# A change to a kernel

A Trainium2 kernel in Tile. Each change is traced through the code before it is run; then its result is given, and at the end why.

## The inputs

From the reference program:

~~~python
kernel_name = 'mk_conv_seq_d4_conv_nchw512_0ebaa5'
~~~

The reference program's inputs, by name, type and shape:

~~~text
x: float32 [8, 512, 32, 32]
L0_conv_gn_scale: float32 [512]
L0_conv_gn_bias: float32 [512]
L0_conv_qkv_w: float32 [1536, 512]
L0_conv_qkv_b: float32 [1536]
L0_conv_proj_w: float32 [512, 512]
L0_conv_proj_b: float32 [512]
L0_conv_inl_w: float32 [512, 512]
L0_conv_inl_b: float32 [512]
L1_conv_Wq: float32 [64, 512]
L1_conv_bq: float32 [64]
L1_conv_Wk: float32 [64, 512]
L1_conv_bk: float32 [64]
L1_conv_Wv: float32 [512, 512]
L1_conv_bv: float32 [512]
L2_conv_bias: float32 [512]
L2_conv_up_filter: float32 [12]
L2_conv_down_filter: float32 [12]
L3_conv_router_w: float32 [8, 512]
L3_conv_router_b: float32 [8]
L3_conv_w1: float32 [8, 128, 512, 1, 1]
L3_conv_w2: float32 [8, 128, 128, 3, 3]
L3_conv_w3: float32 [8, 512, 128, 1, 1]
L3_conv_g1: float32 [128]
L3_conv_b1: float32 [128]
L3_conv_m1: float32 [128]
L3_conv_v1: float32 [128]
L3_conv_g2: float32 [128]
L3_conv_b2: float32 [128]
L3_conv_m2: float32 [128]
L3_conv_v2: float32 [128]
L3_conv_g3: float32 [512]
L3_conv_b3: float32 [512]
L3_conv_m3: float32 [512]
L3_conv_v3: float32 [512]
~~~

## The kernel

This version passes the check below. Parts that the changes do not touch are left out, as marked.

~~~python
from contextlib import ExitStack, nullcontext
import concourse.bass as bass
import concourse.tile as tile
from concourse import mybir
from concourse.bass import ts
from concourse.masks import make_identity
from concourse._compat import with_exitstack
F32 = mybir.dt.float32
BF16 = mybir.dt.bfloat16
AF = mybir.ActivationFunctionType
ALU = mybir.AluOpType
AX = mybir.AxisListType
PSUM = bass.MemoryType.PSUM
DRAM = bass.MemoryType.DRAM
P = 128
B, C, H, W = 8, 512, 32, 32
S = H * W
CC = C // P
SC = S // P
HALF = 512
NH = 8
HD = C // NH
NE = 8
# ... lines 24 to 26 left out
QR = C // 2
WX = 2 * C + 9 * P
WU = 2 * C + 12 * P
NR = P // NE
NL = W // NE
WE = NE * WX
# ... lines 33 to 41 left out
def tile_sequence(ctx: ExitStack, tc: tile.TileContext, a: dict, out: bass.AP, shifted: bool):
    nc = tc.nc
    run = "s" if shifted else "u"
    const = ctx.enter_context(tc.tile_pool(name=f"const_{run}", bufs=1))
    big = ctx.enter_context(tc.tile_pool(name=f"big_{run}", bufs=7))
    work = ctx.enter_context(tc.tile_pool(name=f"work_{run}", bufs=2))
    small = ctx.enter_context(tc.tile_pool(name=f"small_{run}", bufs=4))
    spill = ctx.enter_context(tc.tile_pool(name=f"spill_{run}", bufs=1, space=DRAM))
    ps_sc = ctx.enter_context(tc.tile_pool(name=f"ps_sc_{run}", bufs=2, space=PSUM))
    ps_tp = ctx.enter_context(tc.tile_pool(name=f"ps_tp_{run}", bufs=2, space=PSUM))
    ps_mm = ctx.enter_context(tc.tile_pool(name=f"ps_mm_{run}", bufs=2, space=PSUM))
    def big_tile(name, shape):
        return big.tile(shape, F32, tag="big", name=name)
    def bank(pool=None, name="mm"):
        pool = pool or ps_mm
        return pool.tile([P, HALF], F32, tag="bank", name=name)
    def tmp(name, n=HALF):
        if n == HALF:
            return work.tile([P, n], F32, tag="half", name=name, bufs=4)
        return work.tile([P, n], F32, tag="tmp", name=name, bufs=6)
    def sums(name):
        return work.tile([P, S], F32, tag="sums", name=name, bufs=2)
# ... lines 64 to 100 left out
    def layer2_constants():
        both = big_tile("setup", [P, 2, S])
        setup, apart = both[:, 0, :], both[:, 1, :]
# ... lines 104 to 119 left out
        at_up_h = count("up_h", [[-2, W]], 5, 1)
# ... lines 121 to 128 left out
        def placed(name, idx, taps):
            n = idx.shape[1]
            t = scratch(f"placed_{name}", n)
            at = apart[:, 0 : n * NTAP].rearrange("p (n k) -> p n k", k=NTAP)
# ... lines 133 to 136 left out
            nc.vector.tensor_tensor(at, at, wide[1], ALU.mult)
            nc.vector.tensor_reduce(t, at, AX.X, ALU.add)
            return t
        def turned(name, op, t):
            rows, n = op.shape[1], t.shape[1]
# ... lines 142 to 146 left out
            ps = bank(ps_tp, f"turned_{name}")
            nc.tensor.transpose(ps[:, 0:rows], wide[0:rows, :], ident[0:rows, 0:rows])
            nc.vector.tensor_copy(op, ps[:, 0:rows])
        yield
        t = placed("up_h", at_up_h, taps_up)
        yield
        turned("up_h", up_h, t)
        yield
        t = placed("up_v", at_up_v, taps_up)
        yield
        turned("up_v", up_v, t)
        yield
        t = placed("dn_h", at_dn_h, taps_dn)
        yield
        turned("dn_h", dn_h, t)
        yield
        nc.vector.tensor_scalar_mul(dn_v, placed("dn_v", at_dn_v, taps_dn), SQRT2)
        yield
    across = [
        spill.tile([UP * H, QR], F32, name=f"across_{run}_{e}", tag=f"across_{e}") for e in range(2)
    ]
    back = [
        spill.tile([UP * H, QR], F32, name=f"back_{run}_{e}", tag=f"back_{e}") for e in range(2)
# ... lines 170 to 174 left out
    pooled = const.tile([P, CC, B], F32, name="pooled")
    router_w = const.tile([P, CC, NE], F32, name="router_w")
    router_b = const.tile([P, NE], F32, name="router_b")
    rw = const.tile([P, B, NE], F32, name="rw")
    blend = {
        "early": const.tile([P, B, NL], F32, name="blend_early"),
        "last": const.tile([P, 2, NR], F32, name="blend_last"),
    }
    nc.gpsimd.memset(blend["last"], 0.0)
    nc.gpsimd.memset(blend["early"], 0.0)
    here = {"last": ident.rearrange("p (g e) -> p g e", e=NE)}
    folded = const.tile([P, NL, NE], F32, name="folded")
    nc.vector.tensor_reduce(
        folded.rearrange("p l e -> p (l e)"), ident.rearrange("p (r k) -> p k r", k=W),
        AX.X, ALU.add,
    )
    here["early"] = folded
    mixed = {
        "early": spill.tile([P, WE], F32, name=f"mixed_{run}", tag="mixed"),
        "last": spill.tile([NR, WE], F32, name=f"mixed_last_{run}", tag="mixed_last"),
    }
    def mixed_of(b):
        if b == EARLY:
            return [(slice(0, P), mixed["last"].rearrange("g (p c) -> (g p) c", c=WX))]
        rows = [mixed["early"][W * r + NL * b : W * r + NL * b + NL, :] for r in range(4)]
        return [
            (slice(W * r, W * r + W), row.rearrange("g (p c) -> (g p) c", c=WX))
            for r, row in enumerate(rows)
        ]
    class Router:
        def __init__(self, first, n):
            self.images, self.n = slice(first, first + n), n
            self.name = f"{first}_{n}"
        def sums(self):
            n = self.n
            t = tmp(f"parts_{self.name}")[:, 0 : n * CC * NE]
            parts = t.rearrange("p (b c e) -> p b c e", b=n, c=CC)
            means = pooled[:, :, self.images].rearrange("p c b -> p b c")
            for c in range(CC):
                nc.vector.tensor_tensor(
                    parts[:, :, c, :], means[:, :, c].unsqueeze(2).to_broadcast([P, n, NE]),
                    router_w[:, c, :].unsqueeze(1).to_broadcast([P, n, NE]), ALU.mult,
                )
            nc.vector.tensor_add(parts[:, :, 0:2, :], parts[:, :, 0:2, :], parts[:, :, 2:4, :])
            self.parts = parts[:, :, 0, :]
            nc.vector.tensor_add(self.parts, self.parts, parts[:, :, 1, :])
        def logits(self):
            n, rw_b = self.n, rw[:, self.images, :]
            ps = ps_sc.tile([P, S], F32, tag="scores", name=f"router_{self.name}")
            nc.tensor.matmul(ps[:, 0 : n * NE], ones, self.parts, start=True, stop=True)
            for b in range(n):
                nc.vector.scalar_tensor_tensor(
                    rw_b[:, b, :], ps[:, ts(b, NE)], 1.0 / S, router_b, ALU.mult, ALU.add
# ... lines 228 to 233 left out
        def operator(self, which):
            for _ in self.operators(which):
                pass
        def operators(self, which):
            mask, to = here[which], blend[which]
            n = mask.shape[1]
            for b in range(self.n):
                t = tmp(f"here_{self.name}_{b}")[:, 0 : n * NE]
                t = t.rearrange("p (g e) -> p g e", e=NE)
                gate = rw[:, self.images, :][:, b, :].unsqueeze(1).to_broadcast([P, n, NE])
                nc.vector.tensor_tensor(t, mask, gate, ALU.mult)
                nc.vector.tensor_reduce(to[:, b, :], t, AX.X, ALU.add)
                yield
    PIECES = WE // HALF
    PER = -(-PIECES // 4)
    def counts(t):
        return [max(0, min(2, PER - 2 * t, PIECES - PER * c - 2 * t)) for c in range(4)]
    def load_experts(name, t):
        tile = big_tile(f"{name}_{t}", [P, 4, 2 * HALF])
        for c, n in enumerate(counts(t)):
            if n > 0:
                at = (PER * c + 2 * t) * HALF
                nc.sync.dma_start(tile[:, c, 0 : n * HALF], a["experts"][:, at : at + n * HALF])
        return tile
    def blend_early():
        op = blend["early"].rearrange("p b l -> p (b l)")
# ... lines 260 to 296 stand in the diff
        def load(t):
            tiles[t] = load_experts("last_experts", t)
        n_tiles = -(-PER // 2)
        load(0)
        yield
        for t in range(n_tiles):
            if t + 1 < n_tiles:
                load(t + 1)
            counted = counts(t)
            dst = tmp(f"mix_last_{t}", S)
            for i in range(2):
                if not counted[0] > i:
                    continue
                ps = bank(ps_tp, f"mix_last_{t}_{i}")
                last = 0
                for c in range(4):
                    if counted[c] > i:
                        nc.tensor.matmul(
                            ps[W * c : W * c + W, :], op, tiles[t][:, c, ts(i, HALF)],
                            start=True, stop=True,
                        )
                        last = W * c + W
                nc.scalar.copy(dst[0:last, ts(i, HALF)], ps[0:last, :])
                if i == counted[0] - 1:
                    for c in range(4):
                        n = counted[c] * HALF
                        at = (PER * c + 2 * t) * HALF
                        if n:
                            nc.sync.dma_start(
                                mixed["last"][:, at : at + n], dst[W * c : W * c + NR, 0:n]
                            )
                yield
    spilled = [spill.tile([C, S], F32, name=f"spill_{run}_{b}", tag=f"spill_{b}") for b in range(B)]
    def row_shifts(name, q, k, dst):
        neg_max = small.tile([P, SC], F32, tag="neg_max", name=f"neg_max_{name}")
        for ic in range(SC):
            ps = ps_sc.tile([P, S], F32, tag="scores", name=f"rows_{name}_{ic}")
# ... lines 334 to 338 left out
        ps = ps_sc.tile([P, S], F32, tag="scores", name=f"shift_{name}")
# ... lines 340 to 343 left out
    def scores_T(ps, k, q, shift):
        for r in range(2):
            nc.tensor.matmul(ps[r], k[r], q[r], start=True, stop=(shift is None))
        if shift is not None:
# ... lines 348 to 351 left out
    def channel_stats(b, x):
        stats = small.tile([P, CC, 2, 6], F32, tag="stats", bufs=1, name=f"stats_{b}")
        mv = small.tile([P, CC, 2], F32, tag="mv", bufs=2, name=f"mv_{b}")
        for cc in range(CC):
# ... lines 356 to 358 left out
            yield mv
# ... lines 360 to 369 left out
    def norm_factors(b, mv, made):
        mean_c, var_c = mv[:, :, 0], mv[:, :, 1]
        ps = ps_sc.tile([P, S], F32, tag="scores", name=f"gn_mean_{b}")
# ... lines 373 to 379 left out
        yield
        ps = ps_sc.tile([P, S], F32, tag="scores", name=f"gn_var_{b}")
        nc.tensor.matmul(ps[:, 0:CC], group_mean, dev, start=True, stop=True)
        mul = small.tile([P, CC], F32, tag="gmul", bufs=2, name=f"gmul_{b}")
        nc.scalar.activation(mul, ps[:, 0:CC], AF.Sqrt, bias=eps)
        nc.vector.reciprocal(mul, mul)
        nc.vector.tensor_mul(mul, mul, gn_scale)
        add = small.tile([P, CC], F32, tag="gadd", bufs=2, name=f"gadd_{b}")
        nc.vector.tensor_mul(add, mean, mul)
        nc.vector.tensor_sub(add, gn_bias, add)
        made.extend((mul, add))
        yield
    def group_norm(x, mul, add, eng):
        for cc in range(CC):
            at, by = x[:, cc, :], (mul[:, cc : cc + 1], add[:, cc : cc + 1])
            if eng is nc.vector:
                eng.tensor_scalar(at, at, *by, ALU.mult, ALU.add)
# ... lines 397 to 404 left out
    stored = {
        key: spill.tile([P, len(PARTS), 2, QR], F32, name=f"stored_{run}_{key}", tag=f"w_{key}")
        for key in ("q", "k", "v", "inl", "proj", "v1")
    }
    def weight(key, b):
        if not b:
            return weight_sums(key, *weight_quarters(key, tmp(f"raw_{key}", S)))
        t = wpool.tile([P, len(PARTS), 2, QR], F32, tag="w", name=f"w_{key}_{b}", bufs=3)
        nc.sync.dma_start(t, stored[key])
        return t
    def weight_quarters(key, raw):
        t = wpool.tile([P, len(PARTS), 2, QR], F32, tag="w", name=f"w_{key}_0", bufs=3)
        src = a["qkv_wT"][:, "qkv".index(key) * C :] if key in "qkv" else a[key + "_wT"]
        raw = raw.rearrange("p (a cc o) -> p a cc o", a=2, o=QR)
        a21, a22 = raw[:, 0], raw[:, 1]
        for dst, i, j in ((t[:, 0], 0, 0), (t[:, 1], 0, 1), (a21, 1, 0), (a22, 1, 1)):
            nc.sync.dma_start(
                dst, src[j * QR : j * QR + QR, i * QR : i * QR + QR].rearrange(
# ... lines 423 to 426 left out
    def weight_sums(key, t, a21, a22, held=None):
        if held is not None:
            for i in (3, 5, 2):
                nc.gpsimd.tensor_copy(t[:, i, 0, 0:1], held)
# ... lines 431 to 434 left out
        nc.gpsimd.tensor_scalar(t[:, 2], a22, -1.0, None, ALU.mult)
        nc.gpsimd.dma_start(stored[key], t)
        return t
    def first_sums(t, a21, a22, held):
        nc.vector.tensor_copy(t[:, 3, 0, 0:1], held)
# ... lines 440 to 450 left out
        at = ((0, 1), (7, 2), (6, 3), (5, 4))
# ... lines 452 to 455 left out
        operands = ((b12, b11), (b22, t[0][cc]), (b22, b12), (t[1][cc], b21))
# ... lines 457 to 463 left out
    def product(name, wt, src, sums_of, made, rows=False, within=None):
        banks = {"A": [bank(name=f"{name}_A{u}") for u in range(2)]}
        for key in "XY":
            two = ps_sc.tile([P, S], F32, tag="scores", name=f"{name}_{key}")
            banks[key] = [two[:, ts(u, HALF)] for u in range(2)]
        b11, b21, b22 = src[:, 0:2, 0:HALF], src[:, 2:4, 0:HALF], src[:, 2:4, HALF:S]
        order = (
            ("P1", "A", "A11", b11), ("C11", "A", "A12", b21), ("U2", "X", "S2", 1),
            ("U3", "X", "S3", 2), ("C22", "Y", "S1", 0), ("C21", "X", "-A22", 3),
            ("C12", "Y", "S4", b22),
        )
        for what, key, part, data in order:
            part = wt[:, PARTS.index(part)]
            if isinstance(data, int):
                data = sums_of[data]
            else:
                data = [data[:, cc] for cc in range(2)]
            opens = what in ("P1", "U2", "C22")
            steps = [(u, s, cc) for u in range(2) for s in range(2 if rows else 1) for cc in range(2)]
            if within is not None and what == "U2":
                steps.sort(key=lambda step: step[2])
            for u, s, cc in steps:
                ps = banks[key][u]
                if rows:
                    at = (2 * u + s) * P
                    dst, lhs, rhs = ps[:, ts(s, QR)], data[cc][:, at : at + P], part[:, cc]
                else:
                    dst, lhs, rhs = ps, part[:, cc, ts(u, P)], data[cc]
                nc.tensor.matmul(
                    dst, lhs, rhs, start=(opens and s == 0 and cc == 0),
                    stop=(cc == 1 and s == rows), skip_group_check=True,
                )
                if within is not None and what == "P1" and (u, cc) == (0, 1):
                    within()
            for u in range(2):
                made(what, u, banks[key][u])
            yield
    def all_of(gen):
        for _ in gen:
            pass
# ... lines 504 to 511 left out
    def in_turn(name, wt, src, sums_of, made, rows=False, two_pools=False):
        opened = 0
        terms = {
            "P1": ("A11", src[:, 0:2, 0:HALF]), "C11": ("A12", src[:, 2:4, 0:HALF]),
            "U2": ("S2", 1), "U3": ("S3", 2), "C22": ("S1", 0), "C21": ("-A22", 3),
            "C12": ("S4", src[:, 2:4, HALF:S]),
        }
        alternate = ("P1", "U2", "C11", "U3", "C22", "C21", "C12")
        opens = {"P1": "A", "U2": "X", "C22": "Y"}
        runs = {"P1": "A", "C11": "A", "U2": "X", "U3": "X", "C21": "X", "C22": "Y", "C12": "Y"}
        for u in range(2):
            banks = {}
            for what in alternate:
                part, data = terms[what]
                part = wt[:, PARTS.index(part)]
                if isinstance(data, int):
                    data = sums_of[data]
                else:
                    data = [data[:, cc] for cc in range(2)]
                if what in opens:
                    pool = (ps_mm, ps_tp)[opened % 2] if two_pools else ps_mm
                    opened += 1
                    banks[opens[what]] = bank(pool, f"{name}_{opens[what]}{u}")
                ps = banks[runs[what]]
                for s in range(2 if rows else 1):
                    for cc in range(2):
                        if rows:
                            at = (2 * u + s) * P
                            dst, lhs, rhs = ps[:, ts(s, QR)], data[cc][:, at : at + P], part[:, cc]
                        else:
                            dst, lhs, rhs = ps, part[:, cc, ts(u, P)], data[cc]
                        nc.tensor.matmul(
                            dst, lhs, rhs, start=(what in opens and s == 0 and cc == 0),
                            stop=(cc == 1 and s == rows), skip_group_check=True,
                        )
                made(what, u, ps)
                yield
    def channels(name, dst, bias, apart=False):
        keep = {}
        def made(what, u, ps):
            lo, hi = bias[:, u : u + 1], bias[:, u + 2 : u + 3]
            first, second = slice(0, HALF), slice(HALF, S)
# ... lines 554 to 561 left out
            else:
                at, add, term = {
# ... lines 564 to 569 left out
    def positions(name, dst, row=None, apart=False):
        keep = {}
        def made(what, u, ps):
# ... lines 573 to 584 left out
            second = first if row is None else two(keep["P1+"][u])
# ... lines 586 to 598 left out
            else:
                to, term = {
# ... lines 601 to 634 left out
    def residual(name, x):
        keep = {}
        def made(what, u, ps):
            x11, x12 = x[:, u, 0:HALF], x[:, u, HALF:S]
            x21, x22 = x[:, u + 2, 0:HALF], x[:, u + 2, HALF:S]
            lo, hi = proj_b[:, u : u + 1], proj_b[:, u + 2 : u + 3]
            if what == "P1":
                if u == 0:
                    keep["P1"] = pair_tmp(f"{name}_P1")
                nc.scalar.copy(keep["P1"][u], ps)
                return
            dst, add = {
                "C11": (x11, lo), "U2": (x12, lo), "U3": (x22, hi), "C21": (x21, hi),
                "C22": (x22, None), "C12": (x12, None),
            }[what]
            if add is None:
                nc.vector.tensor_add(dst, ps, dst)
            else:
                nc.vector.scalar_tensor_tensor(dst, ps, add, dst, ALU.add, ALU.add)
            t = keep["P1"][u]
            if what == "U2":
                nc.vector.tensor_add(x12, x12, t)
            elif what == "U3":
                lower = x[:, u + 2, :].rearrange("p (h n) -> p h n", h=2)
                nc.vector.tensor_add(
                    lower, lower, t.unsqueeze(1).to_broadcast([P, 2, HALF])
                )
        return made
# ... lines 663 to 676 left out
    def early_exp(b):
        early = small.tile([P, 1], F32, tag="early", bufs=1, name=f"early_{b}")
        tc.keep_in_program_order(nc.scalar.activation(early, eps, AF.Exp))
    def first_qkv(h, w):
# ... lines 681 to 690 left out
        q, parts = queries(0, h, t, w)
# ... lines 692 to 694 left out
        k, parts = keys(0, h, t, w)
        for _ in range(2):
# ... lines 697 to 700 left out
        v, parts = values(0, h, t, w)
# ... lines 702 to 712 left out
    def layer0(b, q, k, v, w):
        hf = big_tile(f"hf_{b}", [P, CC, S])
        rows = [slice(HD * r, HD * r + HD) for r in range(2)]
# ... lines 716 to 727 left out
        def scores(t):
            g, jc = divmod(t, SC)
            oc, sh = groups[g]
            apart = t == 1
# ... lines 732 to 734 left out
                pair = ps_sc.tile([P, S], F32, tag="scores", name=f"scores_{b}_{t}")
# ... lines 736 to 768 left out
            elif jc == SC - 1:
                nc.vector.scalar_tensor_tensor(
                    accs[g], accs[g], 1.0, e, ALU.mult, ALU.add,
                    accum_out=seen_sums[:, b, g : g + 1],
                )
        def weighted(t):
            g, jc = divmod(t, SC)
            oc, sh = groups[g]
            e = exps.pop(t)
            if jc == 0:
                pool = (ps_mm, ps_tp)[g % 2]
                avs[g] = [bank(pool, f"av_{b}_{g}_{r}") for r in range(2)]
            for r in range(2):
                for c in range(2):
                    nc.tensor.matmul(
                        avs[g][r][rows[c]], v[rows[r], jc, ts(2 * oc + c, HD)],
                        e[rows[r], ts(c, HALF)],
                        start=(jc == 0), stop=(jc == SC - 1),
                    )
            if jc == SC - 1:
                part = tmp(f"part_{b}_{g}", HALF)
                nc.scalar.copy(part, avs[g][0])
                nc.vector.tensor_add(hf[:, oc, ts(sh, HALF)], avs[g][1], part)
        def totalled(g):
            acc, ps = accs.pop(g), avs.pop(g)[0]
            for r in range(2):
                nc.tensor.matmul(
                    ps[rows[r]], ones[:, 0:HD], acc[:, ts(r, HALF)], start=True, stop=True
                )
            totals[g] = ps
            copies[g] = tmp(f"inv_{b}_{g}", HALF)
        def inverse(g, part):
            at = ts(part, QR)
            nc.vector.reciprocal(copies[g][:, at], totals[g][:, at])
        def scaled(g):
            oc, sh = groups[g]
            dst = hf[:, oc, ts(sh, HALF)]
# ... lines 806 to 821 left out
        def totalled_pair(g):
            ps = avs.pop(g)[0]
            del avs[g - 1]
            for r in range(2):
                for j, which in enumerate((g - 1, g)):
                    part = slice(HD * j + W * r, HD * j + W * r + W)
                    nc.tensor.matmul(
                        ps[part], ones[:, 0:W], accs[which][:, ts(r, HALF)], start=True, stop=True
# ... lines 830 to 832 left out
            copies[g] = tmp(f"inv_{b}_{g}", HALF)
        def widened(g):
            for j, which in enumerate((g - 1, g)):
                t = wide_inv[which] = tmp(f"wide_inv_{b}_{which}", HALF)
                for r in range(2):
                    src = copies[g][HD * j + W * r : HD * j + W * r + W, :]
                    for at in (HD * r, HD * r + W):
                        nc.sync.dma_start(t[at : at + W, :], src)
        def scaled_by(g):
            oc, sh = groups[g]
            dst = hf[:, oc, ts(sh, HALF)]
# ... lines 844 to 858 left out
        with tc.manual_schedule(engines={engines.PE, engines.DVE, engines.Activation}):
            router = iter(early_router() if b + 1 == B else ())
            for i in range(steps + lag):
                if i < steps:
                    scores(i)
                if i > 2:
                    next(router, None)
# ... lines 866 to 874 left out
            def last_total():
                quarter_sum(t_hf, hf, 0, (0, 1))
                for at in range(3):
                    closing(last_g, at)
                quarter_sum(t_hf, hf, 1, (0, 1))
                quarter_sum(t_hf, hf, 0, (2, 3))
                quarter_sum(t_hf, hf, 1, (2, 3))
            inner = product(
                name, w["inl"], hf, t_hf, inner_step(name, hf), within=last_total
            )
            for _ in range(2):
                next(inner)
            copied(last_g)
        x = load_x(b)
        operators = layer2_constants() if b == 0 else iter(())
        next(operators, None)
        mixing = iter(())
        if b + 1 == B:
            mixing = blend_early()
            next(mixing)
        all_of(inner)
        for it in (1, 2):
            t = quarter_sums(f"hf_{b}_{it}", hf)
            name = f"inl_{b}_{it}"
            parts = product(name, w["inl"], hf, t, inner_step(name, hf))
# ... lines 900 to 913 stand in the diff
            w["k"] = weight("k", b + 1)
        return x
    def layer1(b, x, w, x_next):
        qk = big_tile(f"qk1_{b}", [P, S + HALF])
        q, k = qk[:, 0:S], qk[:, S : S + HALF].rearrange("d (p j) -> d p j", j=P)
        rows = [slice(HD * r, HD * r + HD) for r in range(2)]
        t_x = quarter_sums(f"x_{b}", x)
        v = big_tile(f"v1_{b}", [P, SC, C])
        values = product(f"v1_{b}", w["v1"], x, t_x, positions(f"v1_{b}", v), rows=True)
        next(values)
        for sh in range(2):
            ps = bank(ps_tp, name=f"qk1_{b}_{sh}")
            project(ps, w["qk1"], 0, x, sh)
            keys = ps[HD:P, :].rearrange("d (p r j) -> d p r j", r=2, j=P)
            for r in range(2):
                dst = k[rows[r], 2 * sh : 2 * sh + 2, :]
                if r == 0:
                    nc.vector.tensor_scalar_add(q[rows[r], ts(sh, HALF)], ps[0:HD, :], qk1_b[0:HD, :])
                    nc.vector.tensor_scalar_add(dst, keys[:, :, r, :], qk1_b[HD:P, :])
                else:
                    nc.scalar.activation(
                        q[rows[r], ts(sh, HALF)], ps[0:HD, :], AF.Identity, bias=qk1_b[0:HD, :]
# ... lines 936 to 940 left out
        if shifted:
            shift = big_tile(f"shift_{b}", [P, S])
            row_shifts(
                f"{b}", [q[rows[r], :] for r in range(2)],
                [qk[rows[r], S : S + HALF] for r in range(2)],
# ... lines 946 to 950 left out
        def scores(t):
            sh, p = divmod(t, SC // 2)
            at = ts(sh, HALF)
            pool = (ps_tp, ps_mm)[t % 2]
            ps = [bank(pool, f"scores1_{b}_{t}_{r}") for r in range(2)]
            scores_T(
                ps, [k[rows[r], p, :] for r in range(2)], [q[rows[r], at] for r in range(2)],
# ... lines 958 to 968 left out
        def totals(sh):
# ... lines 970 to 972 left out
            ps = bank(ps_tp, f"total1_{b}_{sh}")
# ... lines 974 to 977 left out
            at = slice(4 * sh, 4 * sh + 4)
# ... lines 979 to 981 left out
        for _ in range(2):
            next(values)
        for first in range(0, SC, 2):
            for t in (first, first + 1):
                scores(t)
            next(values)
        all_of(values)
        if b + 1 < B:
# ... lines 990 to 993 left out
        for ic in range(SC):
            ps = bank(ps_tp, f"xT_{b}_{ic}")
# ... lines 996 to 1000 left out
        return (eT, v, inv, y), mv if b + 1 < B else None
    def weighted_rows(b, eT, v, inv, y):
        a11, a12, a21, a22 = (eT[i][:, 4 * j : 4 * j + 4, :] for i in range(2) for j in range(2))
        b11, b12, b21, b22 = (
            v[:, 4 * j : 4 * j + 4, ts(k, QR)] for j in range(2) for k in range(2)
# ... lines 1006 to 1010 left out
        def by_two(op, dst, one, two):
            for h in range(2):
                j = slice(2 * h, 2 * h + 2)
                op(dst[:, j], one[:, j], two[:, j])
        add, sub = nc.vector.tensor_add, nc.vector.tensor_sub
        banks = {}
        opens = {"P1": ("A", ps_mm), "U2": ("X", ps_tp), "C22": ("Y", ps_mm)}
        keep = {what: pair_tmp(f"av1_{b}_{what}") for what in ("P1", "U2", "U3")}
        def scaled(src, ic, col):
            for i in range(2):
                dst = y[:, ic + i, ts(col, QR)]
                nc.vector.scalar_tensor_tensor(
                    dst, src[:, ts(i, QR)], inv[:, ic + i : ic + i + 1], dst, ALU.mult, ALU.add
                )
        def made(what, u, ps):
            p1, u2, u3 = (keep[key][u] for key in ("P1", "U2", "U3"))
            if what == "P1":
                nc.scalar.copy(p1, ps)
            elif what == "C11":
                scaled(ps, 2 * u, 0)
            elif what == "U2":
                add(u2, ps, p1)
            elif what == "U3":
                add(u3, ps, p1)
            else:
                t, half, col = {"C12": (u2, 0, 1), "C22": (u3, 1, 1), "C21": (p1, 1, 0)}[what]
                add(t, ps, t)
                scaled(t, 4 * half + 2 * u, col)
        by_two(add, s1, a21, a22)
# ... lines 1040 to 1048 left out
        ):
            for u in range(2):
                if what in opens:
                    banks[key, u] = bank(opens[what][1], f"av1_{b}_{key}{u}")
                ps = banks[key, u]
                for s in range(2):
                    for j in range(4):
                        at = (2 * u + s) * P
                        nc.tensor.matmul(
                            ps[:, ts(s, QR)], left[:, j, at : at + P], right[:, j, :],
# ... lines 1059 to 1062 left out
                yield what, u
# ... lines 1064 to 1066 left out
    class Layer2:
        def __init__(self, b):
            self.b = b
            self.turned, self.back, self.fine = [None] * 2, [None] * 2, {}
            self.coarse = [None] * 2
        def wide(self, e, m, y, copy):
            b, at = self.b, ts(e, QR)
            pairs = [
                ps_sc.tile([P, S], F32, tag="scores", name=f"wide_{b}_{e}_{m}_{i}") for i in range(2)
            ]
            for h in range(2):
                ic = 4 * m + 2 * h
                for r in range(4):
                    part = slice(W * r, W * r + W)
                    nc.tensor.matmul(
                        pairs[r // 2][HD * h : HD * h + HD, ts(r % 2, HALF)], up_h[part, :],
                        y[part, ic : ic + 2, at],
                        start=True, stop=True,
                    )
            dst = across[e].rearrange("(c h k) n -> h c (k n)", h=2, k=16)
            for r in range(0, 4, 2):
                t = tmp(f"wide_{b}_{e}_{m}_{r}", S)
                copy[r // 2](t, pairs[r // 2])
                first = (8 * m + 2 * r) * QR
                for h in range(2):
                    nc.sync.dma_start(dst[h, :, first : first + S], t[HD * h : HD * h + HD, :])
        def turn(self, e):
            t = self.turned[e] = big_tile(f"turned_{self.b}_{e}", [P, 16, QR])
# ... lines 1095 to 1101 stand in the diff
            ]
            for s in range(2):
                for g in range(4):
                    part = slice(W * g, W * g + W)
                    first = 4 * i + 2 * s
                    nc.tensor.matmul(
                        pairs[g // 2][HD * s : HD * s + HD, ts(g % 2, HALF)], up_v[part, :],
                        self.turned[e][part, first : first + 2, :], start=True, stop=True,
                    )
# ... lines 1111 to 1119 stand in the diff
            sent = sums(f"sent_{self.b}_{n}")
            banks = [bank(ps_tp, f"dn_{self.b}_{n}_{s}") for s in range(2)]
            for g in range(4):
                for s in range(2):
                    part = slice(HD * s, HD * s + HD)
                    nc.tensor.matmul(
                        banks[s][W * g : W * g + W, :], dn_v[part, :],
                        fine[g // 2][part, ts(g % 2, HALF)], start=True, stop=True,
                    )
            for s in range(2):
                copy = nc.vector.tensor_copy if s and i % 2 else nc.scalar.copy
                copy(sent[:, ts(s, HALF)], banks[s])
            dst = back[e].rearrange("(r g j) n -> g r (j n)", g=4, j=16)
            for g in range(4):
                nc.sync.dma_start(
                    dst[g, :, ts(i, S)], sent[W * g : W * g + W, :]
                )
        def turn_back(self, e):
            t = self.back[e] = big_tile(f"back_{self.b}_{e}", [P, 16, QR])
# ... lines 1139 to 1141 left out
        def narrow(self, e, i):
            if i == 0:
                banks = [bank(ps_tp, f"narrow_{self.b}_{e}_{i}_{r}") for r in range(2)]
            else:
                pair = ps_sc.tile([P, S], F32, tag="scores", name=f"narrow_{self.b}_{e}_{i}")
                banks = [pair[:, ts(r, HALF)] for r in range(2)]
            if i == 0:
                self.coarse[e] = []
            t = tmp(f"narrow_{self.b}_{e}_{i}", S)
            self.coarse[e].append(t.rearrange("p (r i n) -> p r i n", r=2, i=2))
            for q in range(4):
                for r in range(2):
                    part = slice(HD * r, HD * r + HD)
                    first = 8 * i + q
                    nc.tensor.matmul(
                        banks[r][W * q : W * q + W, :], dn_h[part, :],
                        self.back[e][part, first : first + 5 : 4, :], start=True, stop=True,
                    )
            if i == 0:
                for r in range(2):
                    nc.vector.tensor_copy(t[:, ts(r, HALF)], banks[r])
            else:
                nc.vector.tensor_copy(t, pair)
        def channels(self, e, c, z=None):
            b, cc = self.b, 2 * e + c
            ps = ps_sc.tile([P, S], F32, tag="scores", name=f"zT_{b}_{cc}")
            for r in range(2):
                for i in range(2):
                    for k in range(2):
                        ic = 4 * r + 2 * i + k
                        nc.tensor.transpose(
                            ps[:, ts(ic, P)], self.coarse[e][i][:, r, k, ts(c, P)], ident
                        )
            t = tmp(f"z_{b}_{cc}", S) if z is None else z[:, cc, :]
# ... lines 1176 to 1195 stand in the diff
    def between(b, eT, v, inv, y, x, mv, w):
        two = Layer2(b)
        act = nc.scalar.copy
        with tc.manual_schedule(engines=hand):
            made = []
            factors = norm_factors(b + 1, mv, made)
            for what, u in weighted_rows(b, eT, v, inv, y):
                if (what, u) in (("P1", 1), ("U2", 0)):
                    next(factors)
                elif (what, u) == ("U2", 1):
                    if b == 0:
                        batch_norms()
# ... lines 1208 to 1218 left out
            q, parts = queries(b + 1, x, t, w)
            next(parts)
# ... lines 1221 to 1223 left out
            next(parts)
            two.wide(1, 0, y, (act, act))
            two.turn(1)
            all_of(parts)
            k, parts = keys(b + 1, x, t, w)
            v, value_parts = None, None
            def fill():
                nonlocal v, value_parts
                if next(parts, parts) is parts:
                    if v is None:
                        v, value_parts = values(b + 1, x, t, w)
                    next(value_parts)
            two.fine_passes(fill)
            for e in range(2):
                two.narrow(e, 0)
                two.narrow(e, 1)
                for _ in range(2):
                    next(value_parts)
                two.channels(e, 0)
                two.channels(e, 1)
                for _ in range(4 - 2 * e):
                    next(value_parts)
            all_of(value_parts)
            for key in ("inl", "proj", "v1"):
                w[key] = weight(key, b + 1)
        return q, k, v
    def last_across(b, chain, eT, v, inv, y):
        two = Layer2(b)
        act, dve = nc.scalar.copy, nc.vector.tensor_copy
        with tc.manual_schedule(engines=hand):
            zs[0] = load_z(0)
            for i in range(2):
                wts[i] = load_weights(i)
            for what, u in weighted_rows(b, eT, v, inv, y):
                if (what, u) == ("U3", 1):
                    two.wide(0, 0, y, (act, act))
                elif (what, u) == ("C22", 0):
                    two.wide(0, 1, y, (act, act))
                    two.turn(0)
            zs[1] = load_z(1)
            two.wide(1, 1, y, (act, dve))
# ... lines 1265 to 1270 stand in the diff
        def fill():
            nonlocal done
            next(chain, None)
# ... lines 1274 to 1280 stand in the diff
            for e in range(2):
                two.narrow(e, 0)
                two.narrow(e, 1)
                loads(e)
                for _ in range(2):
                    next(chain, None)
                two.channels(e, 0, z)
                two.channels(e, 1, z)
                for _ in range(4 - 2 * e):
                    next(chain, None)
            all_of(chain)
        return z
# ... lines 1293 to 1298 left out
    with tc.tile_pool(name=f"weights_{run}", bufs=1) as wpool:
        w = {}
        held = {"q": weight_quarters("q", tmp("raw_q", S))}
        raw = big_tile("raw_kv", [P, 2, S])
        for i, key in enumerate("kv"):
            held[key] = weight_quarters(key, raw[:, i, :])
        w["qk1"] = wpool.tile([P, CC, P], F32, name="w_qk1")
        for i, key in enumerate(("q1_wT", "k1_wT")):
# ... lines 1307 to 1314 left out
        for b in range(B):
            x = layer0(b, q, k, v, w)
            if b + 1 < B:
                x_next = load_x(b + 1)
            state, mv = layer1(b, x, w, x_next)
            if b + 1 < B:
                q, k, v = between(b, *state, x_next, mv, w)
            else:
                last = state
    pool3 = ctx.enter_context(tc.tile_pool(name=f"layer3_{run}", bufs=2))
    rim = pool3.tile([P, H + 2, W + 2], F32, bufs=1, name="rim")
    nc.gpsimd.memset(rim, 0.0)
    def load_weights(b):
        wt = pool3.tile([P, WU], F32, tag="weights", bufs=3, name=f"weights_{b}")
        u = wt[:, C : C + 12 * P].rearrange("p (y s o) -> p y s o", y=3, s=4)
        for dst, first, last in (
            (wt[:, 0:C], 0, C),
            (u[:, :, 0:3, :], C, C + 9 * P),
            (wt[:, C + 12 * P :], C + 9 * P, WX),
        ):
            for part, src in mixed_of(b):
                src = src[:, first:last]
                if first == C:
                    src = src.rearrange("p (y s o) -> p y s o", y=3, s=3)
                nc.sync.dma_start(dst[part], src)
        return wt
# ... lines 1341 to 1352 stand in the diff
        count = small.tile([P, 1], F32, tag="count", name="count")
        nc.vector.tensor_reduce(count, within, AX.X, ALU.add)
        columns = seen_sums.rearrange("p b g -> p (b g)")
        nc.vector.tensor_scalar(columns, columns, BOUND, None, ALU.is_le)
        count0 = small.tile([P, 1], F32, tag="count0", name="count0")
        nc.vector.tensor_reduce(count0, columns, AX.X, ALU.add)
        nc.vector.tensor_add(count, count, count0)
        return count
    def within_bound(count):
        ps = bank(ps_tp, "within")
        nc.tensor.matmul(ps[0:1, 0:1], count, ones[:, 0:1], start=True, stop=True)
        redo = small.tile([P, 1], mybir.dt.int32, tag="redo", name="redo")
        nc.vector.tensor_scalar(redo[0:1, :], ps[0:1, 0:1], P * (HALF + B * 2 * NG) - 0.5, None, ALU.is_lt)
        return redo
    def c1(b, g):
        ps = bank(ps_tp, name=f"c1_{b}_{g}")
        project(ps, wts[b][:, 0:C].rearrange("p (cc o) -> p cc o", o=P), 0, zs[b], g)
        inner_rim(b, g, ps)
    def inner_rim(b, g, ps):
        nc.scalar.activation(
            rim[:, 1 + 16 * g : 17 + 16 * g, 1 : W + 1],
            ps.rearrange("p (h w) -> p h w", w=W),
            AF.Relu, bias=bn[0][1], scale=bn[0][0],
        )
    def spread(b):
        d = [rim[:, :, k : k + W - 1 : 2] for k in range(4)]
        t = pool3.tile([P, 4, (H + 2) * W // 2], F32, tag="spread", bufs=1, name=f"spread_{b}")
        to = [t[:, i, :].rearrange("p (h w) -> p h w", w=W // 2) for i in range(4)]
        nc.vector.tensor_add(to[1], d[1], d[2])
        nc.vector.tensor_sub(to[3], d[3], d[1])
        nc.vector.tensor_sub(to[2], d[2], d[1])
        nc.vector.tensor_sub(to[0], d[0], d[2])
# ... lines 1385 to 1393 left out
    def c3(b, h2):
        z = zs[b]
        banks = []
        for oc in range(CC):
            if oc == 2:
                banks.append([bank(ps_tp, f"c3_{b}_{oc}_{i}") for i in range(2)])
            else:
                pair = ps_sc.tile([P, S], F32, tag="scores", name=f"c3_{b}_{oc}")
                banks.append([pair[:, ts(i, HALF)] for i in range(2)])
                banks[oc].append(pair)
        def multiply(oc, i, part=0, parts=1):
            at, n = C + 12 * P + oc * P, HALF // parts
            nc.tensor.matmul(
                banks[oc][i][:, ts(part, n)], wts[b][:, at : at + P],
                h2[:, ts(i, HALF)][:, ts(part, n)], start=True, stop=True,
            )
        def finish(oc, part=0, parts=1):
            scale, bias = bn[2][0][:, oc : oc + 1], bn[2][1][:, oc : oc + 1]
            n = S // parts
            dst = z[:, oc, ts(part, n)]
            apart = dst.rearrange("p (n i) -> p i n", i=2)
            if oc == 2:
                for i in (1, 0):
                    nc.vector.scalar_tensor_tensor(
                        apart[:, i], banks[oc][i], scale, apart[:, i], ALU.mult, ALU.add
                    )
            else:
                pair = banks[oc][2].rearrange("p (i n) -> p i n", i=2)
                nc.vector.scalar_tensor_tensor(
                    apart, pair[:, :, ts(part, n // 2)], scale, apart, ALU.mult, ALU.add
# ... lines 1424 to 1432 left out
        for oc in (2, 3):
            parts = 2 if b + 1 == B and oc == 3 else 1
            for part in range(parts):
                for i in (1, 0):
                    multiply(oc, i, part, parts)
                finish(oc, part, parts)
    def first(b, g):
        ps = bank(name=f"c1_{b}_{g}")
        src = wts[b][:, 0:C].rearrange("p (cc o) -> p cc o", o=P)
        for cc in range(CC):
# ... lines 1443 to 1445 left out
            if cc == 1:
                yield
# ... lines 1448 to 1450 left out
        yield
    def second(b):
        main, odd = (bank(name=f"c2_{b}_{i}") for i in range(2))
        one, two = tmp(f"one_{b}"), tmp(f"two_{b}")
        h2 = tmp(f"h2_{b}", S)
        c2(b, main, 1, True, False)
        nc.scalar.copy(one, main)
        yield
        c2(b, odd, 3, True, True)
        yield
        c2(b, main, 2, False, False)
        nc.scalar.copy(two, main)
        nc.vector.scalar_tensor_tensor(one, one, 2.0, two, ALU.mult, ALU.subtract)
        nc.vector.tensor_add(one, odd, one)
        yield
        nc.scalar.activation(h2[:, ts(1, HALF)], one, AF.Relu, bias=bn[1][1], scale=bn[1][0])
        c2(b, main, 0, False, True)
        nc.scalar.activation(h2[:, ts(0, HALF)], main, AF.Relu, bias=bn[1][1], scale=bn[1][0])
        transform_weights(b + 1)
        yield
        def closed(oc):
            dst = zs[b][:, oc, :]
            nc.scalar.activation(dst, dst, AF.Relu, bias=bn[2][1][:, oc : oc + 1])
            nc.sync.dma_start(out[b, ts(oc, P), :], dst)
        for oc in range(CC):
            scale = bn[2][0][:, oc : oc + 1]
            apart = zs[b][:, oc, :].rearrange("p (n i) -> p i n", i=2)
            at = C + 12 * P + oc * P
            for i in (1, 0):
                ps = bank(name=f"c3_{b}_{oc}_{i}")
                nc.tensor.matmul(
                    ps, wts[b][:, at : at + P], h2[:, ts(i, HALF)], start=True, stop=True
                )
                nc.vector.scalar_tensor_tensor(
                    apart[:, i], ps, scale, apart[:, i], ALU.mult, ALU.add
                )
            if oc:
                closed(oc - 1)
            yield
        closed(CC - 1)
    LEAN = 2
    def lean_images():
        transform_weights(0)
        yield from first(0, 0)
# ... lines 1495 to 1501 left out
    chain = lean_images()
    two = last_across(B - 1, chain, *last)
    mixing = blend_last()
# ... lines 1505 to 1565 left out
def _layout(inp):
# ... lines 1567 to 1597 left out
    experts = np.concatenate([w1, w2, w3], axis=2).reshape(NR, NE, NE, WX)
# ... lines 1599 to 1621 left out
~~~

## The check

Each version is built for the chip and then run in the instruction-level simulator with its race detector on. The run must end, and the outputs must be finite and agree with the reference within bounds. A version can fail by a data race, a semaphore race, a deadlock, NaN or inf, wrong values, a read of memory that it has not written, or a refusal by the build. The simulator fills memory that was never written with NaN and refuses most reads of bytes that still belong to an earlier tile. Tile gives a tile its slot at its first write; tiles of one tag take their slots in the order in which the code first writes them, while other ready work may be reordered; a deadlock over slots is found when the kernel is built.

## Change 1, to the kernel above

~~~diff
--- before.py
+++ after.py
@@ -260,37 +260,35 @@
         rows, n_tiles, ahead = EARLY * NL, -(-PER // 2), 3
         tiles = {t: load_experts("experts", t) for t in range(ahead)}
         yield
-        for t in range(n_tiles):
-            counted = counts(t)
-            dst = [tmp(f"mix_{t}_{r}", S) for r in range(4)]
-            for i in range(counted[0]):
-                pairs = [
-                    ps_sc.tile([P, S], F32, tag="scores", name=f"mix_{t}_{i}_{p}") for p in range(2)
-                ]
-                banks = [pairs[r // 2][:, ts(r % 2, HALF)] for r in range(4)]
-                last = W * sum(n > i for n in counted)
-                for r in range(4):
-                    for c in range(4):
-                        if counted[c] > i:
-                            nc.tensor.matmul(
-                                banks[r][W * c : W * c + W, :], op[W * r : W * r + W, :],
-                                tiles[t][W * r : W * r + W, c, ts(i, HALF)],
-                                start=True, stop=True,
-                            )
-                for r in range(4):
-                    nc.scalar.copy(dst[r][0:last, ts(i, HALF)], banks[r][0:last, :])
-                if i == counted[0] - 1:
-                    for r in range(4):
-                        for c, n in enumerate(counted):
-                            at = (PER * c + 2 * t) * HALF
-                            if n:
-                                (nc.gpsimd if c % 2 else nc.sync).dma_start(
-                                    mixed["early"][W * r : W * r + rows, at : at + n * HALF],
-                                    dst[r][W * c : W * c + rows, 0 : n * HALF],
-                                )
-                    if t + ahead < n_tiles:
-                        tiles[t + ahead] = load_experts("experts", t + ahead)
-                yield
+        stores = mixed["early"].rearrange("(r w) n -> w r n", w=W)
+        for n in range(PER):
+            t, i = divmod(n, 2)
+            banks = [bank(ps_mm, f"mix_{n}_{r}") for r in range(2)]
+            banks += [bank(ps_tp, f"mix_{n}_{r}") for r in (2, 3)]
+            held = [c for c, m in enumerate(counts(t)) if m > i]
+            last = W * len(held)
+            for r in range(4):
+                for c in held:
+                    nc.tensor.matmul(
+                        banks[r][W * c : W * c + W, :], op[W * r : W * r + W, :],
+                        tiles[t][W * r : W * r + W, c, ts(i, HALF)], start=True, stop=True,
+                    )
+            if n % 2:
+                dst = [(tmp(f"mix_{n}_{r}"), slice(r, r + 1)) for r in range(4)]
+            else:
+                dst = [(tmp(f"mix_{n}_{p}", S), slice(2 * p, 2 * p + 2)) for p in range(2)]
+            for to, which in dst:
+                for at, r in enumerate(range(which.start, which.stop)):
+                    nc.scalar.copy(to[0:last, ts(at, HALF)], banks[r][0:last, :])
+            for to, which in dst:
+                for c in held:
+                    (nc.gpsimd if c % 2 else nc.sync).dma_start(
+                        stores[0:rows, which, ts(PER * c + n, HALF)],
+                        to[W * c : W * c + rows, :].rearrange("w (r n) -> w r n", n=HALF),
+                    )
+            if (i or n + 1 == PER) and t + ahead < n_tiles:
+                tiles[t + ahead] = load_experts("experts", t + ahead)
+            yield
     def blend_last():
         op = blend["last"].rearrange("p b g -> p (b g)")
         tiles = {}
@@ -900,14 +898,15 @@
             for i, _ in enumerate(parts):
                 for _ in range(2 if i < 4 else 0):
                     next(operators, None)
+                if 1 < i < 6:
+                    next(mixing, None)
         all_of(operators)
         if b + 1 < B:
             w["q"] = weight("q", b + 1)
         t = quarter_sums(f"hf_{b}_3", hf)
-        if b + 1 < B:
-            all_of(product(f"proj_{b}", w["proj"], hf, t, residual(f"proj_{b}", x)))
-        else:
-            for _ in in_turn(f"proj_{b}", w["proj"], hf, t, residual(f"proj_{b}", x)):
+        parts = product(f"proj_{b}", w["proj"], hf, t, residual(f"proj_{b}", x))
+        for i, _ in enumerate(parts):
+            if 1 < i < 6:
                 next(mixing, None)
         all_of(mixing)
         if b + 1 < B:
@@ -1095,7 +1094,7 @@
             src = across[e].rearrange("(j p) n -> p j n", p=P)
             for i in range(4):
                 nc.sync.dma_start(t[:, ts(i, 4), :], src[:, ts(i, 4), :])
-        def up(self, e, i, apart=False):
+        def up(self, e, i):
             n = 4 * e + i
             pairs = [
                 ps_sc.tile([P, S], F32, tag="scores", name=f"up_{self.b}_{n}_{p}") for p in range(2)
@@ -1111,9 +1110,7 @@
             fine = self.fine[n] = [tmp(f"fine_{self.b}_{n}_{p}", S) for p in range(2)]
             for ps, t in zip(pairs, fine):
                 nc.scalar.mul(t, ps, 0.2)
-                if not apart or t is fine[0]:
-                    nc.vector.tensor_max(t, ps, t)
-            return lambda: nc.vector.tensor_max(fine[1], pairs[1], fine[1])
+                nc.vector.tensor_max(t, ps, t)
         def down(self, e, i):
             n = 4 * e + i
             fine = self.fine.pop(n)
@@ -1176,20 +1173,17 @@
             nc.scalar.activation(t, ps, AF.Copy, accum_out=pooled[:, cc, b : b + 1])
             if z is None:
                 nc.sync.dma_start(spilled[b][ts(cc, P), :], t)
-        def fine_passes(self, fill, apart=False):
+        def fine_passes(self, fill):
             order = [(e, i) for e in range(2) for i in range(4)]
             for n in range(len(order) + 1):
-                second = None
                 if n < len(order):
-                    second = self.up(*order[n], apart)
+                    self.up(*order[n])
                 if n:
                     e, i = order[n - 1]
                     self.down(e, i)
                     if i == 3:
                         self.turn_back(e)
                 fill()
-                if apart and second is not None:
-                    second()
                 fill()
     engines = mybir.EngineType
     hand = {engines.PE, engines.DVE, engines.Activation, engines.SP}
@@ -1265,6 +1259,7 @@
             next(chain)
             two.wide(1, 0, y, (act, dve))
             two.turn(1)
+            next(chain)
         return two
     def last_rows(two, chain, loads):
         done = 0
@@ -1274,7 +1269,7 @@
             done += 1
             loads(done)
         with tc.manual_schedule(engines=hand):
-            two.fine_passes(fill, apart=True)
+            two.fine_passes(fill)
     def last_columns(b, two, chain, loads):
         with tc.manual_schedule(engines=hand):
             z = big_tile(f"z_{b}", [P, CC, S])
@@ -1341,12 +1336,10 @@
     def transform_weights(b):
         u = wts[b][:, C : C + 12 * P].rearrange("p (y s o) -> p y s o", y=3, s=4)
         g0, g1, g2, even = (u[:, :, i, :] for i in range(4))
-        nc.gpsimd.tensor_add(even, g0, g2)
-        nc.gpsimd.tensor_scalar(even, even, 0.5, None, ALU.mult)
-        nc.gpsimd.tensor_scalar(g1, g1, 0.5, None, ALU.mult)
-        nc.gpsimd.tensor_sub(even, even, g1)
-        nc.gpsimd.tensor_add(g1, g1, g1)
-        nc.gpsimd.tensor_add(g1, g1, even)
+        nc.scalar.mul(g1, g1, 0.5)
+        nc.vector.tensor_add(even, g0, g2)
+        nc.vector.scalar_tensor_tensor(even, even, 0.5, g1, ALU.mult, ALU.subtract)
+        nc.vector.scalar_tensor_tensor(g1, g1, 2.0, even, ALU.mult, ALU.add)
     def out_of_bounds():
         within = tmp("within")
         nc.vector.tensor_scalar(within, seen, BOUND, None, ALU.is_le)
~~~

### Trace

1. Hunks in order.
- H1, `blend_early`: one yield per piece `n`. PSUM moves from two "scores" pairs to two `ps_mm` and two `ps_tp` banks. Staging moves to `tmp` tags "tmp" (even n) and "half" (odd n). Stores use a new view `stores` of `mixed["early"]`.
- H2, `layer0`: `next(mixing)` is added inside the two `inl` products at i = 2..5. The last image's `proj` uses `product`, not `in_turn`, with mixing at i = 2..5.
- H3 to H5: `apart` is dropped, and both `tensor_max` run inside `up`.
- H6: one more `next(chain)` in `last_across`.
- H7: the `fine_passes(fill)` call.
- H8, `transform_weights`: six GpSimd ops become one ScalarE op and three VectorE ops.

2. Counts for H1. WX = 1024 + 1152 = 2176 and WE = 8 × 2176 = 17408. PIECES = 34, PER = 9, n_tiles = 5, NL = 4. `EARLY` is left out. The branch `if b == EARLY` in `mixed_of` fits 7, which gives rows = 28.
- `counts(0..2)` = [2,2,2,2].
- `counts(3)`: c = 3 gives 34 − 27 − 6 = 1, so [2,2,2,1].
- `counts(4)`: PER − 8 = 1 and c = 3 is negative, so [1,1,1,0].
- n = 0..6: held = [0,1,2,3], last = 128. n = 7, 8: held = [0,1,2], last = 96.
- Pieces stored are PER·c + n: 0–8, 9–17, 18–26, 27–33. All 34 pieces are written once.

3. Does the store land where the old one did? `stores[w, r, col]` is row 32r + w. The load put piece PER·c + 2t + i = PER·c + n at `tile[:, c, ts(i, HALF)]`, which matches `ts(PER * c + n, HALF)`.
- Even n: `to` is [128, 1024], columns at·512 hold bank r = 2p + at. The source view is [28, 2, 512] and the destination is [28, 2, 512].
- Odd n: both sides are [28, 1, 512].
- Partition stays dim 0 on the SBUF side and r steps inside the row. Rows W·c..W·c+28 lie under `last`, so every byte read was copied.
- Bank partitions 0:last are all written by matmuls with `start=True`, one quadrant each.

4. Row tiles in one bank? The Trainium skill, "PSUM — Partial Sum Buffer", warns that TensorE writes from different row tiles of one tiling mode into one bank and quadrant collide. Row tile r writes only `banks[r]`, and the four banks are four live tiles. `product` uses full 128-row operands in its own tiles. The printed lines put no two row tiles in one tile.

5. Expert loads. Loads fire at n = 1 (tile 3) and n = 3 (tile 4). At n = 5, t + ahead = 5 fails the test. Tile 3 is first read at n = 6 and tile 4 at n = 8, both after their loads. In tag "big" (7 slots) hf, x and tiles 0–2 are held. Tile 3 is requested after the last read of tile 0, which is n = 1, so it waits at worst on earlier work. The peak is unchanged.

6. Slot deadlock on `ps_mm` with mixing inside `product`? `banks["A"]` takes both `ps_mm` slots. `order` runs P1, C11, U2, U3, C22, C21, C12 as i = 0..6. A is last written at C11, and `made("C11")` reads it before the yield of i = 1. Mixing starts after i = 2, so the mix banks wait only on reads already written in program order. X and Y sit in `ps_sc`, which the mix no longer uses. The next product's A banks wait on the ScalarE copies of the last mix step, and those depend only on mix matmuls. `ps_tp`: the printed users (`avs`, `turned`) belong to the attention or to b = 0. This holds provided `inner_step`, which is left out, reads A at P1 and C11 as `residual` does.

7. When the steps run: 4 in it = 1 (n = 0..3), 4 in it = 2 (n = 4..7), n = 8 at i = 2 of `proj`. The later `next(mixing, None)` calls return None. Is `op` ready that much earlier? `early_router` is advanced inside the attention loop when `b + 1 == B`, before `mixing = blend_early()`. Whether it is drained by the end of that loop is decided in lines left out, `early_router` itself among them. The loop has many steps (groups × 8) against a few router yields. `blend["early"]` is memset at the start, so an undrained router would show as wrong values.

8. Tag "half" (4 slots): odd n takes all four at n = 1, 3, 5, 7, all inside `inl` products. If `inner_step` held a "half" tile across i = 3 or 5 and read it later, the fourth copy could have to wait for a slot. `residual` keeps its P1 in `pair_tmp`, whose tag is left out, and so is `inner_step`. In `proj` only n = 8 runs, which is even: two "tmp" tiles beside the kept pair, out of 6. `quarter_sums` is left out too. If its four sums sat in "tmp" with the pair, 4 + 1 + 2 = 7 would exceed 6. A separate tag `sums` exists with 2 slots of 1024 columns. The printed lines show no cycle.

9. `product` for `proj` at b = 7: the call has the same arguments as for earlier images, and `residual.made` handles each `what` for u = 0, 1 with `keep["P1"][u]`. The loop drains `parts`.

10. `up`: two pairs fill both "scores" slots. Each is read by `nc.scalar.mul` and then `tensor_max(t, ps, t)`, one PSUM input, ordered through `t`. Both slots are now released before `fill()`, which is earlier than before. `down` reads `fine` one trip later, as it did.

11. H6: the extra `next(chain)` has no default. It is the second or third advance, and `lean_images` yields through `first(0, 0)` and further, so it does not exhaust. The step uses `zs[0]` and `wts[0]`, loaded at the top of `last_across`, and a `ps_mm` bank, free after `weighted_rows`. The chain now runs two steps ahead of `done` in `loads(done)`. Does it reach `wts[b + 1]` or `zs[b + 1]` before the load? `wts[1]` and `zs[1]` are loaded in `last_across`. Later loads and `loads` are left out (1495–1565). Within the 18 fills the chain covers roughly image 0 and part of image 1. The removal of `apart` together with a shift of one step is consistent with moving a long VectorE step. Nothing printed fails here.

12. H8 arithmetic. Old: even = (g0+g2)/2 − g1/2, then g1 = 2·(g1/2) + even. New: g1 ← g1/2, even ← g0+g2, even ← 0.5·even − g1, g1 ← 2·g1 + even. The results are the same. `even` (s = 3) is not loaded by `load_weights` and is first written by `tensor_add` before any read. All operands are fp32 SBUF starting at partition 0, with [128, 3, 128] patterns. The ScalarE write of g1 precedes its VectorE read in program order and Tile supplies the wait. Under the manual schedule these ops now wait in the ACT and DVE queues on weight loads. Those loads are issued earlier on SP and wait on mixed stores from `layer0` or, for image 7, from `blend_last`, so the wait points backwards.

13. Weighing. No printed line gives a fault on every schedule. The remaining risks are a slot cycle on "tmp" through the unseen `inner_step`, and the chain shifted against `loads`. The riskiest new access is the mix banks in `ps_mm` inside a running `product`. It is closed by `if 1 < i < 6`, which starts after C11, the last use of A. The version is expected to pass.

Verdict before the run: it passes the check (chance of passing: 70 in 100).

### Result

The version passed the check. It also gave the right result on a Trainium2 chip.

## Why change 1 passed

A near version failed with a data race:

~~~text
PsumBankConflict: PSUM bank conflict (core 0): PE WRITE(mix_0_0_0_0_17540) and the earlier PE WRITE(mix_0_0_0_0_17540) both use PSUM bank 4, partitions 0-31, and nothing orders them: the earlier instruction is PE instruction #9149 and engine PE is only synchronized with PE instructions through #9136. PSUM collision: two Tensor Engine matmuls from different row tiles (stationary operands at SBUF partitions 0 and 32, tiling mode 32x32) write the same PSUM bank quadrant (partitions 0-31 and 0-31) without ordering. The PE array runs different row tiles of one tiling mode concurrently; on trn2 this is NRT error 1004 (PSUM_COLLISION) at 4 or more fp32 columns per matmul and silently wrong sums at  [cut]
~~~

From that version to this one (the hunks that bear on the fault; 2 others are left out):

~~~diff
--- before.py
+++ after.py
@@ -262,30 +262,32 @@
         yield
         stores = mixed["early"].rearrange("(r w) n -> w r n", w=W)
-        for t in range(n_tiles):
-            counted = counts(t)
-            for i in range(counted[0]):
-                for h in range(2):
-                    banks = [bank(ps_tp, f"mix_{t}_{i}_{h}_{p}") for p in range(2)]
-                    held = [c for c, n in enumerate(counted) if n > i]
-                    for r in range(4):
-                        for c in held:
-                            nc.tensor.matmul(
-                                banks[r // 2][W * c : W * c + W, ts(r % 2, QR)],
-                                op[W * r : W * r + W, :],
-                                tiles[t][W * r : W * r + W, c, ts(2 * i + h, QR)],
-                                start=True, stop=True,
-                            )
-                    for p in range(2):
-                        dst = tmp(f"mix_{t}_{i}_{h}_{p}")
-                        nc.scalar.copy(dst[0 : W * len(held), :], banks[p][0 : W * len(held), :])
-                        for c in held:
-                            at = (PER * c + 2 * t + i) * HALF + h * QR
-                            (nc.gpsimd if c % 2 else nc.sync).dma_start(
-                                stores[0:rows, 2 * p : 2 * p + 2, at : at + QR],
-                                dst[W * c : W * c + rows, :].rearrange("w (r n) -> w r n", r=2),
-                            )
-                    if i == counted[0] - 1 and h == 1 and t + ahead < n_tiles:
-                        tiles[t + ahead] = load_experts("experts", t + ahead)
-                    yield
+        for n in range(PER):
+            t, i = divmod(n, 2)
+            banks = [bank(ps_mm, f"mix_{n}_{r}") for r in range(2)]
+            banks += [bank(ps_tp, f"mix_{n}_{r}") for r in (2, 3)]
+            held = [c for c, m in enumerate(counts(t)) if m > i]
+            last = W * len(held)
+            for r in range(4):
+                for c in held:
+                    nc.tensor.matmul(
+                        banks[r][W * c : W * c + W, :], op[W * r : W * r + W, :],
+                        tiles[t][W * r : W * r + W, c, ts(i, HALF)], start=True, stop=True,
+                    )
+            if n % 2:
+                dst = [(tmp(f"mix_{n}_{r}"), slice(r, r + 1)) for r in range(4)]
+            else:
+                dst = [(tmp(f"mix_{n}_{p}", S), slice(2 * p, 2 * p + 2)) for p in range(2)]
+            for to, which in dst:
+                for at, r in enumerate(range(which.start, which.stop)):
+                    nc.scalar.copy(to[0:last, ts(at, HALF)], banks[r][0:last, :])
+            for to, which in dst:
+                for c in held:
+                    (nc.gpsimd if c % 2 else nc.sync).dma_start(
+                        stores[0:rows, which, ts(PER * c + n, HALF)],
+                        to[W * c : W * c + rows, :].rearrange("w (r n) -> w r n", n=HALF),
+                    )
+            if (i or n + 1 == PER) and t + ahead < n_tiles:
+                tiles[t + ahead] = load_experts("experts", t + ahead)
+            yield
     def blend_last():
         op = blend["last"].rearrange("p b g -> p (b g)")
~~~

The change could most easily have broken in the mix matmuls of `blend_early`, where four row tiles `op[W * r : W * r + W, :]` write the same quadrants `W * c : W * c + W`.

The rule is in the Trainium skill, "PSUM — Partial Sum Buffer", and the message agrees with it: TensorE writes from different row tiles of one tiling mode into one bank and quadrant, without ordering, collide, here on disjoint columns, with error 1004 at 4 or more fp32 columns.

The near version wrote `banks[r // 2][W * c : W * c + W, ts(r % 2, QR)]`. `bank` is `[P, HALF]` fp32, one 2 KiB bank, so r = 0 and r = 1 shared it in 256-column halves. The message names that case: tile `mix_0_0_0_0`, stationary operands at partitions 0 and 32, bank 4, partitions 0-31. That is c = 0 of the first step. That version on a chip: not run.

This version writes `banks[r][W * c : W * c + W, :]`, with two banks from `ps_mm` and two from `ps_tp`, so each row tile has its own bank. The original kernel's `pairs[r // 2][:, ts(r % 2, HALF)]` was safe because each 512-column half of a "scores" tile is a whole bank.

The trace in hindsight. Step 4 decided it: row tile r writes only `banks[r]`. Step 13 ranked the `ps_mm` slots as riskiest, but the near failure lay at step 4's place.

Step 4, "no two row tiles in one tile": true of the mix, but not of all printed lines. `up`, `wide` and `narrow` at i = 1 put two in one "scores" tile, a bank each.

Step 6, copies "depend only on mix matmuls": they also need a free `tmp` slot, 4 in "half" or 6 in "tmp". Its list of printed `ps_tp` users is also short: `layer1`, `down`, `narrow` and others take banks there too, at other times than the mix.

Steps 6, 7, 8 and 11 rested on left-out lines or guesses (`inner_step`, `early_router`, `quarter_sums`, `loads`). The pass settles them: no slot cycle, `op` ready in time, and the shifted chain read nothing unloaded.

To carry over. When a change repacks the PSUM outputs of matmuls whose stationary operands start at different 32-partition offsets, work out bank and quadrant for each row tile. Two row tiles of one tiling mode in one bank and quadrant, with nothing to order them, collide even on disjoint columns, so give each its own bank.
